# Prologue of the fused attention and FFN kernel: pacing of the staged weight and input feeds, PSUM banks for the bias products, and placement of the constant loads on the GpSimd queue

A Trainium2 kernel in raw Bass for eight cores, reviewed for correctness before it was run.

## The reference

~~~python
import numpy as np
import jax
import jax.numpy as jnp
def _softmax(x, axis=-1):
    return jax.nn.softmax(x, axis=axis)
def _gelu(x):
    return jax.nn.gelu(x, approximate=True)
def _silu(x):
    return jax.nn.silu(x)
def _sigmoid(x):
    return jax.nn.sigmoid(x)
def _layernorm(x, axis=-1, eps=1e-5):
    m = jnp.mean(x, axis=axis, keepdims=True)
    v = jnp.var(x, axis=axis, keepdims=True)
    return (x - m) / jnp.sqrt(v + eps)
def _scatter_add(tgt, idx, src, axis=0):
    return tgt.at[idx].add(src)
def _segment_sum(src, seg, n):
    return jax.ops.segment_sum(src, seg, n)
kernel_name = 'mk_seq_postln_d1_jaxref_1024_c2f0b5'
def setup_inputs(seed: int = 0):
    np.random.seed(seed)
    _w = jnp.asarray
    def _L0_attn_setup():
        import jax, jax.numpy as jnp
        import numpy as np
        import math
        D = 1024
        key = jax.random.key(seed)
        ks = jax.random.split(key, 5)
        B, S = (4, 2048)
        scale = 1.0 / math.sqrt(D)
        x = jax.random.normal(ks[0], (B, S, D), dtype=jnp.float32)
        W_qkv = jax.random.normal(ks[1], (D, 3 * D), dtype=jnp.float32) * scale
        b_qkv = jax.random.normal(ks[2], (3 * D,), dtype=jnp.float32) * 0.01
        W_out = jax.random.normal(ks[3], (D, D), dtype=jnp.float32) * scale
        b_out = jax.random.normal(ks[4], (D,), dtype=jnp.float32) * 0.01
        return {'x': x, 'W_qkv': W_qkv, 'b_qkv': b_qkv, 'W_out': W_out, 'b_out': b_out}
    _L0_attn_in = _L0_attn_setup()
    def _L0_ffn_setup():
        import jax, jax.numpy as jnp
        import numpy as np
        DM, NE, ES, ESZ = (1024, 16, 4, 64)
        BATCH, SEQ = (8, 2048)
        key = jax.random.key(seed)
        k = jax.random.split(key, 5)
        scale = 0.02
        return {'x': jax.random.normal(k[0], (BATCH, SEQ, DM), dtype=jnp.float32), 'controller': jax.random.normal(k[1], (DM, NE, ES), dtype=jnp.float32) * scale, 'f1': jax.random.normal(k[2], (DM, NE, ES, ESZ), dtype=jnp.float32) * scale, 'f2': jax.random.normal(k[3], (NE, ES, ESZ, DM), dtype=jnp.float32) * scale, 'bias': jax.random.normal(k[4], (NE, ES, ESZ), dtype=jnp.float32) * scale}
    _L0_ffn_in = _L0_ffn_setup()
    _d = {
        "L0_attn_x": _L0_attn_in["x"],
        "L0_attn_W_qkv": _L0_attn_in["W_qkv"],
        "L0_attn_b_qkv": _L0_attn_in["b_qkv"],
        "L0_attn_W_out": _L0_attn_in["W_out"],
        "L0_attn_b_out": _L0_attn_in["b_out"],
        "L0_ffn_controller": _L0_ffn_in["controller"],
        "L0_ffn_f1": _L0_ffn_in["f1"],
        "L0_ffn_f2": _L0_ffn_in["f2"],
        "L0_ffn_bias": _L0_ffn_in["bias"],
    }
    _x0 = _d["L0_attn_x"]
    _d["L0_attn_x"] = jax.random.normal(jax.random.fold_in(jax.random.key(seed), 1), (8, 4096, 1024), dtype=_x0.dtype)
    del _x0
    return _d
def reference(L0_attn_x, L0_attn_W_qkv, L0_attn_b_qkv, L0_attn_W_out, L0_attn_b_out, L0_ffn_controller, L0_ffn_f1, L0_ffn_f2, L0_ffn_bias):
    def _L0_attn_ref(x, W_qkv, b_qkv, W_out, b_out):
        import jax, jax.numpy as jnp
        import numpy as np
        import math
        D = 1024
        qkv = x @ W_qkv + b_qkv
        q, k, v = jnp.split(qkv, 3, axis=-1)
        inv_sqrt_d = 1.0 / math.sqrt(D)
        scores = jnp.einsum('bqd,bkd->bqk', q, k) * inv_sqrt_d
        attn = jax.nn.softmax(scores, axis=-1)
        ctx = jnp.einsum('bqk,bkd->bqd', attn, v)
        return ctx @ W_out + b_out
    def _L0_ffn_ref(x, controller, f1, f2, bias):
        import jax, jax.numpy as jnp
        import numpy as np
        DM, NE, ES, ESZ = (1024, 16, 4, 64)
        BATCH, SEQ = (8, 2048)
        ne = controller.shape[1]
        d = x.shape[-1]
        grouped = x.reshape(x.shape[:-2] + (-1, ne, d))
        logits = jnp.einsum('...btd,des->...btes', grouped, controller)
        tie = jnp.linspace(0.0, 1e-06, ne, dtype=logits.dtype).reshape(ne, 1, 1)
        logits = logits + tie
        perm = (logits == jnp.max(logits, axis=-3, keepdims=True)).astype(x.dtype)
        sel = jnp.einsum('...btd,...btes->...besd', grouped, perm)
        inner = jax.nn.relu(jnp.einsum('...besd,desf->...besf', sel, f1) + bias)
        inter = jnp.einsum('...besf,esfd->...besd', inner, f2)
        out = jnp.einsum('...besd,...btes->...btd', inter, perm)
        return out.reshape(x.shape)
    x = L0_attn_x
    x = _layernorm(x + _L0_attn_ref(x, L0_attn_W_qkv, L0_attn_b_qkv, L0_attn_W_out, L0_attn_b_out), axis=-1)
    x = _layernorm(x + _L0_ffn_ref(x, L0_ffn_controller, L0_ffn_f1, L0_ffn_f2, L0_ffn_bias), axis=-1)
    return x
~~~

## The kernel before

This version passed the check below.

Parts that the change does not touch are left out, as marked.

~~~python
import numpy as np
import ml_dtypes
from contextlib import ExitStack
import concourse.bass as bass
import concourse.mybir as mybir
from concourse.bass_utils import run_bass_kernel_spmd
F32 = mybir.dt.float32
BF16 = mybir.dt.bfloat16
AF = mybir.ActivationFunctionType
ALU = mybir.AluOpType
AX = mybir.AxisListType
S = 4096
D = 1024
NC = 8
ES = 64
FW = 64
G = S // 16
NT = S // 128
NH = 2 * NT
SCALE = 1.0 / 32.0
class Line:
    def __init__(self, sem):
        self.sem = sem
        self.n = 0
        self.ops = []
        self.passed = {}
    def wait(self, *tokens):
        for t in tokens:
            if t is not None and t[1] > self.passed.get(t[0], 0):
                self.passed[t[0]] = t[1]
                self.ops.append(("wait", t[0], t[1]))
    def do(self, fn):
        self.ops.append(("do", fn, None))
    def mark(self, fn):
        self.n += 1
        self.ops.append(("mark", fn, self.sem))
        return (self.sem, self.n)
def build_nc():
    nc = bass.Bass("TRN2", target_bir_lowering=False)
    def din(name, shape, dt=F32):
        return nc.dram_tensor(name, shape, dt, kind="ExternalInput").ap()
    x_d = din("x", [S, D])
    xt_d = din("xt", [D, S])
    wqt_d = din("wqt", [D, D])
    wkt_d = din("wkt", [D, D])
    wvt_d = din("wvt", [D, D])
    wo_d = din("wo", [D, D])
    bcol_d = din("bcol", [128, 24])
    bout_d = din("bout_t", [128, D])
    ctrl_d = din("ctrl", [128, NC * 128])
    f1_d = din("f1", [32 * 128, 1024])
    f2_d = din("f2", [ES * FW, D])
    fbias_d = din("fbias_t", [128, 32])
    tie_d = din("tie", [128, 136])
    glmask_d = din("glmask", [128, 8])
    ident_d = din("ident", [128, 128], BF16)
    y_d = nc.dram_tensor("y", [S, D], F32, kind="ExternalOutput").ap()
    hsp_d = nc.dram_tensor("hsp", [S, D], BF16, kind="Internal").ap()
    f1b_d = nc.dram_tensor("f1b", [32 * 128, 1024], BF16, kind="Internal").ap()
    f2b_d = nc.dram_tensor("f2b", [ES * FW, D], BF16, kind="Internal").ap()
    stack = ExitStack()
    def sb(name, shape, dt):
        return stack.enter_context(nc.sbuf_tensor(name, shape, dt))
    A = sb("arenaA", [128, 32768], BF16)
    B = sb("xT", [128, 32768], BF16)
    V = sb("vw", [128, 32768], BF16)
    WC = sb("wcrow", [128, 1024], F32)
    PC = sb("permC", [128, S], BF16)
    CB = sb("ctrlb", [128, NC * 128], BF16)
    IDT = sb("identb", [128, 128], BF16)
    FBT = sb("fbias", [128, 32], F32)
    GLM = sb("glm", [128, 8], F32)
    BC = sb("bcols", [128, 24], F32)
    BCB = sb("bcolsb", [128, 24], BF16)
    UB = sb("ubias", [128, 8], F32)
    SM = sb("small", [128, 64], F32)
    BN = sb("bnbuf", [128, 160], F32)
    PS = stack.enter_context(nc.psum_tensor("ps", [128, 4096], F32))
    def bank(i):
        return PS[:, i * 512:(i + 1) * 512]
    WV, WO, W2, AM = 0, 8192, 16384, 24576
    QP, P, PT, XR, HB, HT, RT = 0, 4096, 6144, 10240, 16384, 18432, 20480
    XRF = A[:, XR:XR + 6144].bitcast(F32)
    LGF = A[:, RT:RT + 544].bitcast(F32)
    LG = LGF[:, 0:128]
    TIE = LGF[:, 128:256]
    PEN = LGF[:, 256:264]
    GMX = LGF[:, 264:272]
    SCR = A[:, RT + 544:RT + 1568]
    PTM = A[:, 22528:24576]
    WQ, WK, STG = 0, 8192, 16384
    STF = V[:, STG:STG + 16384].bitcast(F32)
    CO = PC[:, 0:2048].bitcast(F32)
    BO = PC[:, 2048:4096].bitcast(F32)
    EPS = SM[:, 0:1]
    T, VE, C, GP, SP = Line("sT"), Line("sV"), Line("sC"), Line("sG"), Line("sS")
    chans = {}
    def dma(q, chan, dst, src, **kw):
        chans[chan] = chans.get(chan, 0) + 16
        q.ops.append(("dma", lambda e, d=dst, s=src, k=kw: e.dma_start(d, s, **k), chan))
        return (chan, chans[chan])
    def mm(out, lhsT, rhs, first, last, mark=False, **kw):
        fn = lambda e, o=out, l=lhsT, r=rhs, a=first, z=last, k=kw: e.matmul(o, l, r, start=a, stop=z, **k)
        if mark:
            return T.mark(fn)
        T.do(fn)
    def tpose(out, src, ident):
        return T.mark(lambda e, o=out, s=src, i=ident: e.transpose(o, s, i))
    def act(out, src, func, **kw):
        return C.mark(lambda e, o=out, s=src, f=func, k=kw: e.activation(o, s, f, **k))
    def ve(method, *a, **kw):
        return VE.mark(lambda e, m=method, a=a, k=kw: m(e, *a, **k))
    copy = lambda e, *a, **k: e.tensor_copy(*a, **k)
    tt = lambda e, *a, **k: e.tensor_tensor(*a, **k)
    ts = lambda e, *a, **k: e.tensor_scalar(*a, **k)
    stt = lambda e, *a, **k: e.scalar_tensor_tensor(*a, **k)
    rmax = lambda e, *a, **k: e.reduce_max(*a, **k)
    recip = lambda e, *a, **k: e.reciprocal(*a, **k)
    bns = lambda e, *a, **k: e.bn_stats(*a, **k)
    bna = lambda e, *a, **k: e.bn_aggr(*a, **k)
    mset = lambda e, *a, **k: e.memset(*a, **k)
    d_bc = dma(C, "bc", BC[:], bcol_d)
    t_eps = ve(mset, EPS, 1e-5)
    C.wait(t_eps)
    act(SM[:, 1:2], EPS, AF.Identity)
    VE.wait(d_bc)
    t_bcb = ve(copy, BCB[:], BC[:])
    def rows(src, d, col, width, dst):
        return (src[d * 128:(d + 1) * 128, col:col + width], dst)
    def halves(src, k, half, at, arena):
        return (src[k * 256:(k + 1) * 256, half * 512:half * 512 + 512].rearrange("(t p) c -> p t c", p=128),
                arena[:, at + k * 2048:at + (k + 1) * 2048].rearrange("p (t c) -> p t c", t=2)[:, :, half * 512:half * 512 + 512])
    feeds = []
    for right, left, r_at, l_at, arena in ((wkt_d, wqt_d, WK, WQ, V), (wo_d, wvt_d, WO, WV, A)):
        for k in range(4):
            for d in (2 * k, 2 * k + 1):
                feeds.append(rows(right, d, 0, 1024, arena[:, r_at + d * 1024:r_at + (d + 1) * 1024]))
            feeds.append(halves(left, k, 0, l_at, arena))
        for k in range(4):
            feeds.append(halves(left, k, 1, l_at, arena))
    for b in range(4):
        for c in range(NC):
            feeds.append(rows(xt_d, c, b * 1024, 1024, B[:, c * S + b * 1024:c * S + (b + 1) * 1024]))
    fed = [None] * len(feeds)
    def feed(j):
        src, dst = feeds[j]
        slot = STF[:, (j % 8) * 1024:(j % 8 + 1) * 1024]
        if len(dst.shape) == 3:
            slot = slot.rearrange("p (t c) -> p t c", t=2)
        if j >= 8:
            SP.wait(fed[j - 8])
        landed = dma(SP, "st%d" % (j % 8), slot, src)
        if j % 2 == 0:
            VE.wait(landed)
            fed[j] = ve(copy, dst, slot)
        else:
            C.wait(landed)
            fed[j] = act(dst, slot, AF.Identity)
    bank_free = [None] * 8
    def product(dst, left, right, first_feed, part):
        for d in range(NC):
            T.wait(fed[first_feed + d // 2 * 3 + d % 2], fed[first_feed + (12 + d // 2 if part else d // 2 * 3 + 2)])
            for r in range(4):
                for h in range(2):
                    bk = r * 2 + h
                    if d == 0:
                        T.wait(bank_free[bk])
                    row = part * 4 + r
                    done = mm(bank(bk), left(d)[:, row * 128:(row + 1) * 128],
                              right(d)[:, h * 512:(h + 1) * 512], d == 0, d == NC - 1, mark=True)
                    if d == NC - 1:
                        out = A[:, dst + row * 1024 + h * 512:dst + row * 1024 + (h + 1) * 512]
                        yield bk, done, out
    def evacuate(triples):
        toks = []
        for n, (bk, done, out) in enumerate(triples):
            if n % 2 == 0:
                VE.wait(done)
                bank_free[bk] = ve(copy, out, bank(bk))
            else:
                C.wait(done)
                bank_free[bk] = act(out, bank(bk), AF.Identity)
            toks.append(bank_free[bk])
        return toks
    wk = lambda d: V[:, WK + d * 1024:WK + (d + 1) * 1024]
    wq = lambda d: V[:, WQ + d * 1024:WQ + (d + 1) * 1024]
    wv = lambda d: A[:, WV + d * 1024:WV + (d + 1) * 1024]
    wo = lambda d: A[:, WO + d * 1024:WO + (d + 1) * 1024]
    def feed_to(n):
        while fed_n[0] < n:
            feed(fed_n[0])
            fed_n[0] += 1
    fed_n = [0]
    feed_to(15)
    am_done = evacuate(list(product(AM, wq, wk, 0, 0)))
    feed_to(23)
    am_done += evacuate(list(product(AM, wq, wk, 0, 1)))
    feed_to(27)
    T.wait(t_bcb, bank_free[0], bank_free[1], bank_free[2])
    for m in range(NC):
        for d in range(NC):
            t_u = mm(bank(0)[:, m:m + 1], wk(d)[:, m * 128:(m + 1) * 128], BCB[:, d:d + 1],
                     d == 0, d == NC - 1, mark=(d == NC - 1))
    for h in range(2):
        for d in range(NC):
            t_wc = mm(bank(1 + h), BCB[:, 8 + d:9 + d].broadcast_to([128, 128]),
                      wq(d)[:, h * 512:(h + 1) * 512], d == 0, d == NC - 1, mark=(d == NC - 1))
    VE.wait(t_u)
    t_ub = ve(copy, UB[:], bank(0)[:, 0:8])
    VE.wait(t_wc)
    t_wcs = ve(copy, WC[:], PS[:, 512:3 * 512])
    bank_free[0], bank_free[1], bank_free[2] = t_ub, t_wcs, t_wcs
    feed_to(35)
    GP.wait(fed[30])
    d_bo = dma(GP, "bo", BO, bout_d)
    d_cb = dma(GP, "cb", CB[:], ctrl_d)
    d_id = dma(GP, "id", IDT[:], ident_d)
    d_fb = dma(GP, "fb", FBT[:], fbias_d)
    d_gl = dma(GP, "gl", GLM[:], glmask_d)
    w2_done = evacuate(list(product(W2, wv, wo, 16, 0)))
    feed_to(42)
    w2_done += evacuate(list(product(W2, wv, wo, 16, 1)))
    T.wait(bank_free[0], bank_free[1])
    for h in range(2):
        for d in range(NC):
            t_co = mm(bank(h), BCB[:, 16 + d:17 + d].broadcast_to([128, 128]),
                      wo(d)[:, h * 512:(h + 1) * 512], d == 0, d == NC - 1, mark=(d == NC - 1))
    VE.wait(t_co, d_bo)
    t_co2 = ve(tt, CO, PS[:, 0:1024], BO, ALU.add)
    bank_free[0], bank_free[1] = t_co2, t_co2
    def values(t, bank_of):
        if t % 8 == 0:
            b = t // 8
            T.wait(*[fed[32 + b * 8 + c] for c in range(NC)])
        if t < 12:
            feed_to(min(42 + 2 * (t + 1), 64))
        if t == 16:
            VE.wait(*fed)
        for h in range(2):
            bk = bank_of(h)
            T.wait(bank_free[bk])
            for c in range(NC):
                done = mm(bank(bk), B[:, c * S + t * 128:c * S + (t + 1) * 128],
                          A[:, W2 + c * 1024 + h * 512:W2 + c * 1024 + (h + 1) * 512],
                          c == 0, c == NC - 1, mark=(c == NC - 1))
            VE.wait(done, t_co2)
            bank_free[bk] = ve(tt, V[:, t * 1024 + h * 512:t * 1024 + (h + 1) * 512],
                               bank(bk), CO[:, h * 512:(h + 1) * 512], ALU.add)
        return bank_free[bk], done
    T.wait(*w2_done)
    for t in range(NT - 2):
        values(t, lambda h: (t * 2 + h + 2) % 8)
    cast_tok = [None, None]
    casts = [0]
    def cast_piece(n):
        if n < 32:
            cast_tok[0] = dma(GP, "fc1", f1b_d[n * 128:(n + 1) * 128, :], f1_d[n * 128:(n + 1) * 128, :])
        else:
            m = n - 32
            cast_tok[1] = dma(GP, "fc2", f2b_d[m * 128:(m + 1) * 128, :], f2_d[m * 128:(m + 1) * 128, :])
    XV = lambda i: XRF[:, (i % 3) * 1024:(i % 3 + 1) * 1024]
    HV = lambda i: A[:, HB + (i % 2) * 1024:HB + (i % 2 + 1) * 1024]
    HTV = lambda i: A[:, HT + (i % 2) * 1024:HT + (i % 2 + 1) * 1024]
    def sm(i, k, n=1):
        o = 4 + (i % 2) * 28 + k
        return SM[:, o:o + n]
    x_land = [None] * NT
    xr_free = [None] * NT
    c_tok = [None] * NT
    mx_tok = {}
    nb_tok = {}
    ex_tok = {}
    pt_tok = {}
    ct_tok = {}
    fac_tok = [None] * NT
    w_tok = [None] * NT
    m1_tok = [None] * NT
    m2_tok = [None] * NT
    agg_tok = [None] * NT
    rs_tok = [None] * NT
    h_tok = [None] * NT
    ht_tok = [None] * NT
    hst_tok = [None] * NT
    lgm_tok = [None] * NT
    lg_tok = [None] * NT
    prm_tok = [None] * NT
    ptr_tok = [None] * NT
    ptm_tok = [None] * NT
    d_tie = [None]
    def load_x(i):
        if i < NT:
            SP.wait(xr_free[i - 3] if i >= 3 else t_co)
            x_land[i] = dma(SP, "xr%d" % (i % 3), XV(i), x_d[i * 128:(i + 1) * 128, :])
    q_done = [None]
    def q_block(b):
        for m in range(NC):
            bk = m % 4
            T.wait(bank_free[bk])
            for c in range(NC):
                done = mm(bank(bk), A[:, AM + c * 1024 + m * 128:AM + c * 1024 + (m + 1) * 128],
                          B[:, c * S + b * 512:c * S + (b + 1) * 512], c == 0, c == NC - 1, mark=(c == NC - 1))
            q_done[0] = done
            C.wait(done)
            bank_free[bk] = act(A[:, QP + m * 512:QP + (m + 1) * 512], bank(bk), AF.Identity, bias=UB[:, m:m + 1])
        return bank_free[3]
    def scores(n):
        i, h = n // 2, n % 2
        for kb in range(4):
            T.wait(bank_free[kb])
            for c in range(NC):
                done = mm(bank(kb), A[:, QP + c * 512 + (i % 4) * 128:QP + c * 512 + (i % 4 + 1) * 128],
                          B[:, c * S + h * 2048 + kb * 512:c * S + h * 2048 + (kb + 1) * 512],
                          c == 0, c == NC - 1, mark=(c == NC - 1))
            mx_tok[n, kb] = done
    def maximum(n, kb):
        VE.wait(mx_tok[n, kb])
        mx_tok[n, kb] = ve(rmax, sm(n // 2, kb), bank(kb), AX.X)
    def row_const(i):
        VE.wait(x_land[i], t_wcs, c_tok[i - 1] if i >= 1 else None)
        c_tok[i] = ve(stt, SCR if i else A[:, PT + 2048:PT + 3072], XV(i), 1.0, WC[:], ALU.mult, ALU.mult, accum_out=sm(i, 5))
    def half_bias(n):
        i, h = n // 2, n % 2
        VE.wait(mx_tok[n, 3], ex_tok.get((n - 1, 1)))
        t = ve(rmax, sm(i, 4), sm(i, 0, 4), AX.X)
        VE.wait(t)
        t = ve(tt, sm(i, 6 + h), sm(i, 4), sm(i, 5), ALU.add)
        VE.wait(t)
        nb_tok[n] = ve(ts, sm(i, 8), sm(i, 6 + h), sm(i, 5), -SCALE, ALU.subtract, ALU.mult)
    def exponent(n):
        i, h = n // 2, n % 2
        C.wait(nb_tok[n])
        for p in range(2):
            C.wait(pt_tok.get((n - 1, p)))
            ex_tok[n, p] = act(A[:, P + p * 1024:P + (p + 1) * 1024], PS[:, p * 1024:(p + 1) * 1024], AF.Exp,
                               bias=sm(i, 8), scale=SCALE, accum_out=sm(i, 10 + 2 * h + p))
            bank_free[2 * p] = bank_free[2 * p + 1] = ex_tok[n, p]
    def turn(n):
        for p in range(2):
            SP.wait(ex_tok[n, p], ct_tok.get(n - 2))
            dst = A[:, PT + (n % 2) * 2048 + p * 1024:PT + (n % 2) * 2048 + (p + 1) * 1024].rearrange(
                "p (c r) -> p c r", c=8)
            pt_tok[n, p] = dma(SP, "pt%d" % ((n % 2) * 2 + p), dst, A[:, P + p * 1024:P + (p + 1) * 1024],
                               transpose=True)
    def context(n):
        i, h = n // 2, n % 2
        if n == 0:
            T.wait(t_co_used)
        for kt in range(16):
            if kt % 8 == 0:
                T.wait(pt_tok[n, kt // 8])
            for v in range(2):
                bk = 4 + 2 * h + v
                if kt == 0:
                    T.wait(bank_free[bk])
                done = mm(bank(bk), A[:, PT + (n % 2) * 2048 + kt * 128:PT + (n % 2) * 2048 + (kt + 1) * 128],
                          V[:, (h * 16 + kt) * 1024 + v * 512:(h * 16 + kt) * 1024 + (v + 1) * 512],
                          kt == 0, kt == 15, mark=(kt == 15))
        ct_tok[n] = done
    def weights_of(i):
        VE.wait(nb_tok[2 * i], nb_tok[2 * i + 1])
        t = ve(tt, sm(i, 14), sm(i, 6), sm(i, 7), ALU.max)
        VE.wait(t)
        t = ve(ts, sm(i, 15), sm(i, 14), -SCALE, None, ALU.mult)
        C.wait(t)
        t = act(sm(i, 16, 2), sm(i, 6, 2), AF.Exp, bias=sm(i, 15), scale=SCALE)
        VE.wait(t, ex_tok[2 * i + 1, 1])
        t = ve(tt, sm(i, 18, 2), sm(i, 10, 4).rearrange("p (h t) -> p h t", t=2)[:, :, 0],
               sm(i, 10, 4).rearrange("p (h t) -> p h t", t=2)[:, :, 1], ALU.add)
        VE.wait(t)
        t = ve(tt, sm(i, 18, 2), sm(i, 18, 2), sm(i, 16, 2), ALU.mult)
        VE.wait(t)
        t = ve(tt, sm(i, 20), sm(i, 18), sm(i, 19), ALU.add)
        VE.wait(t)
        t = ve(recip, sm(i, 21), sm(i, 20))
        VE.wait(t)
        w_tok[i] = ve(ts, sm(i, 22, 2), sm(i, 16, 2), sm(i, 21), None, ALU.mult)
    def merge1(i):
        VE.wait(ct_tok[2 * i], w_tok[i], x_land[i])
        m1_tok[i] = ve(stt, XV(i), PS[:, 4 * 512:6 * 512], sm(i, 22), XV(i), ALU.mult, ALU.add)
        bank_free[4] = bank_free[5] = m1_tok[i]
    def merge2(i):
        VE.wait(ct_tok[2 * i + 1], m1_tok[i])
        m2_tok[i] = ve(stt, XV(i), PS[:, 6 * 512:8 * 512], sm(i, 23), XV(i), ALU.mult, ALU.add)
        bank_free[6] = bank_free[7] = m2_tok[i]
    def stats(i):
        VE.wait(m2_tok[i])
        o = (i % 2) * 16
        ve(bns, BN[:, o:o + 6], XV(i)[:, 0:512])
        t = ve(bns, BN[:, o + 6:o + 12], XV(i)[:, 512:1024])
        VE.wait(t)
        agg_tok[i] = ve(bna, BN[:, o + 12:o + 14], BN[:, o:o + 12])
    def rstd(i):
        o = (i % 2) * 16
        C.wait(agg_tok[i], t_eps)
        t = act(BN[:, o + 14:o + 15], BN[:, o + 13:o + 14], AF.Ln, bias=EPS)
        C.wait(t)
        rs_tok[i] = act(BN[:, o + 14:o + 15], BN[:, o + 14:o + 15], AF.Exp, scale=-0.5)
    def normal(i):
        o = (i % 2) * 16
        VE.wait(rs_tok[i], hst_tok[i - 2] if i >= 2 else None, ht_tok[i - 2] if i >= 2 else None)
        h_tok[i] = ve(ts, HV(i), XV(i), BN[:, o + 12:o + 13], BN[:, o + 14:o + 15], ALU.subtract, ALU.mult)
        xr_free[i] = h_tok[i]
    def store_h(i):
        GP.wait(h_tok[i])
        hst_tok[i] = dma(GP, "h%d" % (i % 2), hsp_d[i * 128:(i + 1) * 128, :], HV(i))
        SP.wait(h_tok[i], lgm_tok[i - 2] if i >= 2 else None)
        ht_tok[i] = dma(SP, "ht%d" % (i % 2), HTV(i).rearrange("p (c r) -> p c r", c=8), HV(i), transpose=True)
    def chosen_bank(i):
        return (3, 3) if i == NT - 1 else (6, 4)
    def logits(i):
        bk = chosen_bank(i)[0]
        T.wait(ht_tok[i], bank_free[bk], d_cb)
        for c in range(NC):
            done = mm(bank(bk)[:, 0:128], CB[:, c * 128:(c + 1) * 128], HTV(i)[:, c * 128:(c + 1) * 128],
                      c == 0, c == NC - 1, mark=(c == NC - 1))
        lgm_tok[i] = done
    def choose(i):
        bk = chosen_bank(i)[0]
        VE.wait(lgm_tok[i], d_tie[0])
        t = ve(tt, LG, bank(bk)[:, 0:128], TIE, ALU.add)
        bank_free[bk] = t
        VE.wait(t)
        l3 = LG.rearrange("p (g t) -> p g t", t=16)
        t = ve(rmax, GMX, l3, AX.X)
        VE.wait(t)
        t = ve(tt, GMX, GMX, PEN, ALU.add)
        VE.wait(t, t_co_used)
        prm_tok[i] = ve(tt, PC[:, i * 128:(i + 1) * 128].rearrange("p (g t) -> p g t", t=16), l3,
                        GMX.unsqueeze(2).broadcast_to([128, 8, 16]), ALU.is_equal)
    def turn_perm(i):
        bk = chosen_bank(i)[1]
        T.wait(prm_tok[i], bank_free[bk], d_id)
        ptr_tok[i] = tpose(bank(bk)[:, 0:64].bitcast(BF16), PC[:, i * 128:(i + 1) * 128], IDT[:])
    def keep_perm(i):
        VE.wait(ptr_tok[i])
        bk = chosen_bank(i)[1]
        v = bank(bk)[:, 0:64].bitcast(BF16).rearrange("p (q g e) -> p q e g", q=2, g=2)
        ptm_tok[i] = ve(rmax, PTM[:, i * 64:(i + 1) * 64].rearrange("p (q e) -> p q e", q=2), v, AX.X)
        bank_free[bk] = ptm_tok[i]
    SEL, INN, PB, F1S = 0, 8192, (24576, 16384), 28672
    INP, YS = (0, 16384), 24576
    YF = A[:, YS:YS + 8192].bitcast(F32)
    ST, MV, RS, SH = 32, 128, 144, 152
    hl_tok = {}
    pb_tok = {}
    g_tok = {}
    sel_tok = {}
    f1_ld = [None] * 32
    f1_tok = {}
    f2_ld = []
    in_tok = {}
    s_tok = {}
    inp_tok = {}
# ... lines 454 to 463 left out
    def load_h(k, lo, hi, half):
        SP.wait(mx_tok[NH - 1, 3], pt_tok[NH - 1, 0], pt_tok[NH - 1, 1], *[hst_tok[t] for t in range(lo, hi)])
        cols = slice(half * 512, half * 512 + 512)
        tok = dma(SP, "hl%d" % (k + 10 * half),
                  B[:, lo * 1024:hi * 1024].rearrange("p (t d) -> p t d", d=1024)[:, :, cols],
                  hsp_d[lo * 128:hi * 128, :].rearrange("(t p) d -> p t d", p=128)[:, :, cols])
# ... lines 470 to 472 left out
    def choices(ec, b):
        GP.wait(*[ptm_tok[t] for t in range(b * 8, b * 8 + 8)])
        GP.wait(d_gl, am_free[0])
        if ec == 1:
            GP.wait(hst_tok[NT - 1], hst_tok[NT - 2], ht_tok[NT - 1], ht_tok[NT - 2], lgm_tok[NT - 1])
        if ec >= 2:
            GP.wait(g_tok[(ec - 2) * 8 + 7, 2 * b + 1])
        o = PB[ec % 2] + b * 1024
        dst = A[:, o:o + 1024].rearrange("p (t g e i) -> p t g e i", t=8, g=2, e=16)
        src = PTM[:, b * 512:(b + 1) * 512].rearrange("p (t e) -> p t e", t=8)[:, :, ec * 16:(ec + 1) * 16]
        for g in range(2):
            pb_tok[ec, b] = GP.mark(lambda e, d=dst[:, :, g], s=src, g=g: e.tensor_tensor(
                d, s.unsqueeze(3).broadcast_to([128, 8, 16, 4]),
                GLM[:, g * 4:(g + 1) * 4].unsqueeze(1).unsqueeze(1).broadcast_to([128, 8, 16, 4]), ALU.mult))
    def gather(u, b, q):
        ec, c = u // 8, u % 8
        bk = b % 4 if u >= 3 or b >= 6 else b % 3
        T.wait(bank_free[bk], pb_tok[ec, b // 2])
        for k in range(4):
            t = b * 4 + k
            T.wait(hl_tok[t, c // 4])
            o = PB[ec % 2] + t * 128
            done = mm(bank(bk)[:, k * 128:(k + 1) * 128],
                      B[:, t * 1024 + c * 128:t * 1024 + (c + 1) * 128], A[:, o:o + 128],
                      k == 0, k == 3, mark=(k == 3))
        g_tok[u, b] = done
        src = bank(bk).rearrange("p (t x i) -> p x t i", t=4, i=4)
        o = SEL + (u % 2) * 4096
        dst = A[:, o:o + 4096].rearrange("p (x b t i) -> p x b t i", x=32, b=8, i=4)[:, :, b]
# ... lines 502 to 504 left out
        else:
            tok = ve(copy, dst, src)
        bank_free[bk] = tok
        sel_tok[u, b] = tok
    def load_f1(u):
        SP.wait(am_free[0], cast_tok[0], f1_tok.get((u - 4, True)))
        o = F1S + (u % 4) * 1024
        f1_ld[u] = dma(SP, "f1%d" % (u % 4), A[:, o:o + 1024], f1b_d[u * 128:(u + 1) * 128, :])
    def product1(u, parts=(0, 1)):
        ec, c = u // 8, u % 8
# ... lines 515 to 518 left out
        for pl in range(8):
            if c == 0 and pl % 2 == 0:
                T.wait(bank_free[4 + pl // 2])
            out = PS[:, 2048 + pl * 256:2048 + (pl + 1) * 256].rearrange("p (g n) -> p g n", g=2)
            for r in range(2):
                pos = 4 * (pl // 2) + 2 * r + pl % 2
                done = mm(out[64 * r:64 * r + 64, :, lo:hi], A[:, o + (pl * 2 + r) * 64:o + (pl * 2 + r + 1) * 64],
                          sel[:, :, pos, lo:hi], c == 0 and pl % 2 == 0 and lo == 0, c == 7 and pl % 2 == 1,
                          mark=(pl == 7 and r == 1))
        for k in parts:
            f1_tok[u, k == 1] = done
    def rectify(ec):
        for pl in range(8):
            pr = ec * 8 + pl
            q = C if (pl // 2) % 2 == 0 else VE
            q.wait(f1_tok[ec * 8 + 7, True], d_fb)
            src = PS[:, 2048 + pl * 256:2048 + (pl + 1) * 256].rearrange("p (g b i) -> p g b i", g=2, b=4)
            dst = A[:, INN:INN + 8192].rearrange("p (b r g i) -> p r g b i", b=4, r=32, g=2)[:, pr]
            if q is C:
                tok = act(dst, src, AF.Relu, bias=FBT[:, pr:pr + 1])
            else:
                tok = ve(ts, dst, src, FBT[:, pr:pr + 1], 0.0, ALU.add, ALU.max)
            in_tok[pr] = tok
            bank_free[4 + pl // 2] = tok
    def load_f2(k):
        SP.wait(ct_tok[NH - 1], cast_tok[1])
        f2_ld.append(dma(SP, "f2%d" % k, V[:, k * 4096:(k + 1) * 4096].rearrange("p (r d) -> p r d", d=1024),
                         f2b_d[k * 512:(k + 1) * 512, :].rearrange("(r p) d -> p r d", p=128)))
    def made_in(j, k):
        return (k % (4 if j < 3 else 2)) * 2
    def product2(j, k):
# ... lines 550 to 553 left out
        for m in range(2):
            for h in range(2):
                for r in range(2):
                    pr = h * 16 + 2 * k + m
                    T.wait(f2_ld[pr // 4], in_tok[pr])
                    lo, hi = 64 * r, 64 * r + 64
                    done = mm(PS[64 * h:64 * h + 64, (b0 + r) * 512 + m * 256:(b0 + r) * 512 + (m + 1) * 256],
                              A[lo:hi, INN + b * 2048 + pr * 64:INN + b * 2048 + (pr + 1) * 64],
                              V[lo:hi, pr * 1024 + dq * 256:pr * 1024 + (dq + 1) * 256],
                              m == 0, m == 1, mark=(m == 1 and h == 1 and r == 1))
        s_tok[j, k] = done
    def product2_out(j, k, q):
        b0 = made_in(j, k)
        src = PS[:, b0 * 512:b0 * 512 + 1024].rearrange("p (e d w) -> p d e w", e=4, w=2)
        o = INP[j % 2]
        dst = A[:, o:o + 8192].rearrange("p (d e w) -> p d e w", e=32, w=2)[:, :, 4 * k:4 * k + 4]
# ... lines 570 to 572 left out
        else:
            tok = ve(copy, dst, src)
        bank_free[b0] = bank_free[b0 + 1] = tok
        inp_tok[j, k] = tok
# ... lines 577 to 588 left out
    def hrv(m):
        if m >= 52:
            return A[:, INP[0] + (m - 52) * 512:INP[0] + (m - 51) * 512]
        return WC[:].bitcast(BF16)[:, (m % 4) * 512:(m % 4 + 1) * 512]
    def load_hr(m, q=SP):
        b, i, half, t = place(m)
        q.wait(c_tok[NT - 1], sw_tok[14] if m >= 52 else co_tok[m - 4] if m >= 4 else None)
        hr_ld[m] = dma(q, "hr%d" % (m % 4 if m < 52 else m - 48), hrv(m), hsp_d[t * 128:(t + 1) * 128, half * 512:(half + 1) * 512])
    def combine(m):
        b, i, half, t = place(m)
        bk = summed_in(m)
        T.wait(bank_free[bk], hr_ld[m], sw_tok[m // 8 * 2], sw_tok[m // 8 * 2 + 1])
        mm(bank(bk), IDT[:], hrv(m), True, False)
        vals = B[:, half * 16384:(half + 1) * 16384].rearrange("p (g d k w) -> p g d k w", g=16, k=2, w=2)
        for k in range(4):
            done = mm(bank(bk)[32 * k:32 * k + 32, :], PC[:, t * 128 + k * 32:t * 128 + (k + 1) * 32],
                      vals[:, 2 * i + k // 2, :, k % 2], False, True, mark=(k == 3), tile_position=(0, 32 * k))
        co_tok[m] = done
        if m + 4 < 52:
            load_hr(m + 4)
    def combine_last(m, part):
        b, i, half, t = place(m)
        bk = summed_in(m)
        if part == 0:
            T.wait(bank_free[bk], hr_ld[m], sw_tok[14])
            mm(bank(bk), IDT[:], hrv(m), True, False)
        else:
            T.wait(sw_tok[15])
        vals = B[:, 16384:32768].rearrange("p (g d k w) -> p g d k w", g=16, k=2, w=2)
        for k in range(4):
            done = mm(bank(bk)[32 * k:32 * k + 32, part * 256:(part + 1) * 256],
                      PC[:, t * 128 + k * 32:t * 128 + (k + 1) * 32],
                      vals[:, 2 * i + k // 2, part * 128:(part + 1) * 128, k % 2], False, part == 1,
                      mark=(k == 3), tile_position=(0, 32 * k))
        co_tok[m] = done
    def stats2(m):
# ... lines 625 to 630 left out
        else:
            src = bank(summed_in(m))
        st_tok[m] = ve(bns, BN[:, o:o + 6], src)
        if half:
# ... lines 635 to 658 left out
    def keep_last(m):
        b, i, half, t = place(m)
        C.wait(co_tok[m], y_dma[m - 16])
        po_tok[m] = act(YF[:, i * 512:(i + 1) * 512], bank(summed_in(m)), AF.Identity)
        bank_free[summed_in(m)] = po_tok[m]
    def second_last(m):
# ... lines 665 to 667 left out
        C.wait(sh_last[i // 2 * 2], sw_tok[14] if i < 2 else sw_tok[15])
        po_tok[m] = act(out, bank(summed_in(m)), AF.Identity, scale=BN[:, RS + i:RS + i + 1],
                        bias=BN[:, SH + i:SH + i + 1])
        SP.wait(po_tok[m])
        y_dma[m] = dma(SP, "yb%d" % (m - 54), y_d[t * 128:(t + 1) * 128, 512:1024], out)
    def first_last(m, q):
        b, i, half, t = place(m)
# ... lines 675 to 678 left out
        else:
            VE.wait(rs_last[i // 2 * 2], po_tok[m - 8], st_tok[m - 8])
            tok = ve(ts, first, first, BN[:, MV + i * 2:MV + i * 2 + 1], BN[:, RS + i:RS + i + 1],
                     ALU.subtract, ALU.mult)
        GP.wait(tok)
        y_dma[m - 8] = dma(GP, "ya%d" % i, y_d[t * 128:(t + 1) * 128, 0:512], first)
    def shift2(g):
        b, q = g // 2, g % 2
# ... lines 687 to 691 left out
    def finish2(m):
# ... lines 693 to 695 left out
        if not half:
            C.wait(st_tok[m], y_dma[m - 16] if m >= 16 else f1_tok[31, True])
            po_tok[m] = act(first, bank(bk), AF.Identity)
        else:
            o = MV + i * 2
# ... lines 701 to 707 left out
            C.wait(lgm_tok[NT - 1], s_tok[3, 7], s_tok[7, 7] if b else None)
            po_tok[m] = act(second, bank(bk), AF.Identity, scale=BN[:, RS + i:RS + i + 1], bias=BN[:, SH + i:SH + i + 1])
            SP.wait(po_tok[m])
            y_dma[m] = home_used[place_y] = dma(SP, "yb%d" % (place_y + 20), y_d[t * 128:(t + 1) * 128, 512:1024], second)
            GP.wait(sh_tok[t // 4], po_tok[m - 8])
            first_tok[m] = GP.mark(lambda e, f=first, o=o, i=i: e.tensor_scalar(
                f, f, BN[:, o:o + 1], BN[:, RS + i:RS + i + 1], ALU.subtract, ALU.mult))
            GP.wait(first_tok[m])
            y_dma[m - 8] = dma(GP, "ya%d" % i, y_d[t * 128:(t + 1) * 128, 0:512], first)
        bank_free[bk] = po_tok[m]
    homes = [A[:, INN + k * 1024:INN + (k + 1) * 1024].bitcast(F32) for k in (0, 1)]
    homes += [CB[:].bitcast(F32)]
    homes += [A[:, INN + k * 1024:INN + (k + 1) * 1024].bitcast(F32) for k in (2, 3)]
    home_used = [None] * 5
    homes_taken = [0]
    for i in range(3):
        load_x(i)
    T.wait(t_ub)
    C.wait(t_co, t_ub)
    q_block(0)
    row_const(0)
# ... lines 729 to 737 left out
    SP.wait(v_T)
    d_tie[0] = dma(SP, "tie", LGF[:, 128:264], tie_d)
    for n in range(NH + 2):
        e = n + 1
# ... lines 742 to 777 left out
        if n < NH:
            GP.wait(ct_tok.get(n - 1))
            while casts[0] < min(64, (n + 1) * 64 // 52):
                cast_piece(casts[0])
                casts[0] += 1
# ... lines 783 to 838 left out
    for j in range(16):
# ... lines 840 to 844 left out
        for k in range(8):
# ... lines 846 to 850 left out
            if k == 2 and j > 0:
                swap(j - 1)
                if j == 15:
                    for m in (52, 53, 56, 57):
                        load_hr(m, GP)
            if new and 2 <= k <= 5:
                combine((j - 3) * 4 + k - 2)
# ... lines 858 to 864 left out
    for m in (58, 59, 54, 55, 60, 61, 62, 63):
        load_hr(m, GP)
    for m in range(48, 52):
        finish2(m)
# ... lines 869 to 912 left out
    for c, v in chans.items():
        if c[:2] in ("ya", "yb"):
            (GP if c[1] == "a" else SP).wait((c, v))
    for q in (T, VE, C):
        GP.wait((q.sem, q.n))
    names = [q.sem for q in (T, VE, C, GP, SP)] + list(chans)
    sems = {s: stack.enter_context(nc.semaphore(s)) for s in names}
    def run(q, e):
# ... lines 921 to 930 left out
    with stack:
        block.tensor(lambda e: run(T, e))
        block.vector(lambda e: run(VE, e))
        block.scalar(lambda e: run(C, e))
        block.gpsimd(lambda e: run(GP, e))
        block.sync(lambda e: run(SP, e))
    return nc
def _lay_out(W_qkv, b_qkv, W_out, b_out, controller, f1, f2, fbias):
# ... lines 939 to 946 left out
    tie = np.tile(np.linspace(0.0, 1e-6, 16, dtype=np.float32), (128, 8))
# ... lines 948 to 951 left out
    return {
# ... lines 953 to 955 left out
        "bout_t": cc(np.tile(f32(b_out), (128, 1))),
# ... lines 957 to 979 left out
~~~

## The change

The change retunes the start of the kernel so that weight staging, the two weight products and the value projection overlap better. Staged feeds are issued in slightly smaller batches around each product. The bias row and column products move from banks 0 to 2 to banks 5 to 7, so the next weight product can begin in the low banks without waiting for their copies. The controller, identity, FFN bias and mask loads move behind most of the input feeds, leaving early DMA bandwidth to the weights; only the output bias load stays early.

~~~diff
--- before.py
+++ after.py
@@ -190,37 +190,34 @@
         while fed_n[0] < n:
             feed(fed_n[0])
             fed_n[0] += 1
     fed_n = [0]
-    feed_to(15)
+    feed_to(13)
     am_done = evacuate(list(product(AM, wq, wk, 0, 0)))
     feed_to(23)
     am_done += evacuate(list(product(AM, wq, wk, 0, 1)))
     feed_to(27)
-    T.wait(t_bcb, bank_free[0], bank_free[1], bank_free[2])
+    T.wait(t_bcb, bank_free[5], bank_free[6], bank_free[7])
     for m in range(NC):
         for d in range(NC):
-            t_u = mm(bank(0)[:, m:m + 1], wk(d)[:, m * 128:(m + 1) * 128], BCB[:, d:d + 1],
+            t_u = mm(bank(5)[:, m:m + 1], wk(d)[:, m * 128:(m + 1) * 128], BCB[:, d:d + 1],
                      d == 0, d == NC - 1, mark=(d == NC - 1))
     for h in range(2):
         for d in range(NC):
-            t_wc = mm(bank(1 + h), BCB[:, 8 + d:9 + d].broadcast_to([128, 128]),
+            t_wc = mm(bank(6 + h), BCB[:, 8 + d:9 + d].broadcast_to([128, 128]),
                       wq(d)[:, h * 512:(h + 1) * 512], d == 0, d == NC - 1, mark=(d == NC - 1))
     VE.wait(t_u)
-    t_ub = ve(copy, UB[:], bank(0)[:, 0:8])
+    t_ub = ve(copy, UB[:], bank(5)[:, 0:8])
     VE.wait(t_wc)
-    t_wcs = ve(copy, WC[:], PS[:, 512:3 * 512])
-    bank_free[0], bank_free[1], bank_free[2] = t_ub, t_wcs, t_wcs
-    feed_to(35)
-    GP.wait(fed[30])
+    t_wcs = ve(copy, WC[:], PS[:, 3072:4096])
+    bank_free[5], bank_free[6], bank_free[7] = t_ub, t_wcs, t_wcs
+    feed_to(34)
+    GP.wait(fed[27])
     d_bo = dma(GP, "bo", BO, bout_d)
-    d_cb = dma(GP, "cb", CB[:], ctrl_d)
-    d_id = dma(GP, "id", IDT[:], ident_d)
-    d_fb = dma(GP, "fb", FBT[:], fbias_d)
-    d_gl = dma(GP, "gl", GLM[:], glmask_d)
     w2_done = evacuate(list(product(W2, wv, wo, 16, 0)))
-    feed_to(42)
+    feed_to(39)
     w2_done += evacuate(list(product(W2, wv, wo, 16, 1)))
+    feed_to(41)
     T.wait(bank_free[0], bank_free[1])
     for h in range(2):
         for d in range(NC):
             t_co = mm(bank(h), BCB[:, 16 + d:17 + d].broadcast_to([128, 128]),
@@ -232,9 +229,9 @@
         if t % 8 == 0:
             b = t // 8
             T.wait(*[fed[32 + b * 8 + c] for c in range(NC)])
         if t < 12:
-            feed_to(min(42 + 2 * (t + 1), 64))
+            feed_to(min(41 + 2 * (t + 1), 64))
         if t == 16:
             VE.wait(*fed)
         for h in range(2):
             bk = bank_of(h)
@@ -249,8 +246,13 @@
         return bank_free[bk], done
     T.wait(*w2_done)
     for t in range(NT - 2):
         values(t, lambda h: (t * 2 + h + 2) % 8)
+    GP.wait(fed[61])
+    d_cb = dma(GP, "cb", CB[:], ctrl_d)
+    d_id = dma(GP, "id", IDT[:], ident_d)
+    d_fb = dma(GP, "fb", FBT[:], fbias_d)
+    d_gl = dma(GP, "gl", GLM[:], glmask_d)
     cast_tok = [None, None]
     casts = [0]
     def cast_piece(n):
         if n < 32:
~~~

## The check

The check is the build for the chip, then a run in the instruction-level simulator with its race detector on. The run must end, and the outputs must be finite and agree with the reference within bounds. The ways it can end:

A. it passes
B. a data race: two accesses to the same memory (SBUF, PSUM or DRAM) that nothing orders, a PSUM bank conflict among them
C. a semaphore race: a wait that different increments can meet, or an increment or clear that is not ordered with a wait and can change what the wait sees
D. deadlock or hang: instructions wait on each other for ever, whether the build finds the cycle, the simulator stops, or the run times out
E. NaN or inf turns up in an output or on the way
F. wrong values: finite, but they differ from the reference by more than the check allows
G. a read of memory that was never written or still holds another tile's data, or an access out of bounds
H. the build refuses the kernel: no space, an operand or instruction that the hardware rules do not allow, or a check of the builder such as low-precision accumulation
I. the chip stops the program with an error

## The review, before the run

The main risk is in `Line.wait`. It silently drops a token that is `None`, so a wait on a feed not yet issued becomes no wait at all, and a race follows. Each smaller `feed_to` therefore needs checking against what is waited on after it.

**Feed numbering.** Each weight pair takes 16 feeds: 12 interleaved (two right rows, one left half 0) and then 4 for left half 1. The pairs are 0..15 and 16..31. The transposed input is 32..63, eight per block `b`.

**Feed counts against waits.**
- `feed_to(13)` issues 0..12. Part 0 of the first product waits on 0..11. Safe.
- `feed_to(23)` covers part 1, which needs 12..15. Safe.
- The `u` and `wc` products read only weights that T has already waited for.
- `feed_to(34)` issues up to 33. `GP.wait(fed[27])`, W2 part 0 (16..27) and W2 part 1 (28..31) are all set. Safe.
- `values(0)` waits on `fed[32..39]` before its own `feed_to`. The added `feed_to(41)` has issued up to 40. This margin is one feed: `feed_to(39)` alone would have left `fed[39]` as `None`.
- `values(8)` needs 40..47. Trip 7 fed to 41+16=57. Safe.
- Trip 10 feeds to 63 and trip 11 to min(65,64)=64. `VE.wait(*fed)` at t=16 therefore sees all 64 tokens before VE overwrites the staging half of `V`.

**Staging slots.** Slot `j % 8` is reloaded only after `SP.wait(fed[j - 8])`. Slot parity matches the consuming engine, and each `st` channel has one DMA in flight. Moving feeds between batches does not alter this.

**PSUM banks.**
- T waits on `bank_free[5], bank_free[6], bank_free[7]`, the evacuations of the second product part (C, VE, C), before the bias products.
- `bank(6 + h)` covers banks 6 and 7. `PS[:, 3072:4096]` starts at 6*512 and spans exactly those two. `UB` is copied from `bank(5)[:, 0:8]`.
- VE reads bank 5 while T writes 6 and 7, so there is no bank conflict.
- The tokens are stored back as `bank_free[5..7] = t_ub, t_wcs, t_wcs`. W2 part 0 waits on them when it reaches those banks; banks 0..4 still carry their evacuation tokens.
- The eight column groups of `u` in one bank run one after another, as before. A later start clears bits but not finished data.
- `t_co` in banks 0 and 1 waits on the W2 part 1 evacuations.

**AM evacuation before `q_block`.** No wait on `am_done` appears in the code shown. T's waits on bank tokens 6 (VE) and 7 (C) cover every AM copy, because both engines count in order. That is as strong as before.

**Moved loads.** `CB`, `IDT`, `FBT` and `GLM` have no reader between the old and new place.
- `logits` waits on `d_cb`, `turn_perm` on `d_id`, `rectify` on `d_fb` and `choices` on `d_gl`.
- `combine` reads `IDT` on T, after T's `d_id` wait.
- Each load has its own channel. `CB` still casts fp32 to bf16 on the GpSimd queue, as the Trainium skill's page "DMA: Bandwidth & Descriptors" requires.
- Loading `BO` earlier is harmless. Its half of `PC` has no earlier user, and `VE.wait(t_co, d_bo)` guards the read.

**Deadlock.** Every token waited on in the changed region comes from an operation already created, and each engine runs in creation order. Creation order is thus a valid execution order. `GP.wait(fed[61])` waits on C, and feed 61 is created in `values(10)`, before this wait. The GpSimd weight casts merely start later.

**Values and build.** Operands, shapes and accumulation order are the same apart from bank offsets. No new allocation, channel or instruction form appears.

The least trusted place is the wait on `fed[32..39]` at `values(0)`, and it holds by one feed.

A 94%, B 2%, C 1%, D 1%, E 0.3%, F 0.7%, G 0.5%, H 0.4%, I 0.1%

Forecast: A

## The result

The version passed the check. It also gave the right result on a Trainium2 chip.

## An earlier try

An earlier version of this change failed with a data race:

~~~text
RaceCondition: Single-core race (core 0)
READ(xT) without proper synchronization with prior op WRITE(xT) which is Activation instruction #38, but this READ is only synchronized with Activation instructions through #37.
Prior Instruction I-13000 : ACT Activation out=[dt.bfloat16@xT_set+28672:[[32768, 128], [1, 1024]]] in=[dt.float32@vw_set+15360:[[16384, 128], [1, 1024]], 0, 1, 0] func=ActivationFunctionType.Identity  update:S[sC]++1
Current Instruction I-454 :  PE Matmult out=[dt.float32@ps_set+1024:[[4096, 128], [1, 512]]] in=[dt.bfloat16@arenaA_set+23552:[[32768, 128], [1, 512]], dt.bfloat16@xT_set+28672:[[32768, 128], [1, 128]]] start_tensor_calc=False stop_tensor_calc=True tile_size=(128, 128) tile_position=(0, 0)  update:S[sT]++1
~~~

From that version to this one:

~~~diff
--- before.py
+++ after.py
@@ -210,32 +210,33 @@
     VE.wait(t_wc)
     t_wcs = ve(copy, WC[:], PS[:, 3072:4096])
     bank_free[5], bank_free[6], bank_free[7] = t_ub, t_wcs, t_wcs
     feed_to(34)
     GP.wait(fed[27])
     d_bo = dma(GP, "bo", BO, bout_d)
     w2_done = evacuate(list(product(W2, wv, wo, 16, 0)))
     feed_to(39)
     w2_done += evacuate(list(product(W2, wv, wo, 16, 1)))
+    feed_to(41)
     T.wait(bank_free[0], bank_free[1])
     for h in range(2):
         for d in range(NC):
             t_co = mm(bank(h), BCB[:, 16 + d:17 + d].broadcast_to([128, 128]),
                       wo(d)[:, h * 512:(h + 1) * 512], d == 0, d == NC - 1, mark=(d == NC - 1))
     VE.wait(t_co, d_bo)
     t_co2 = ve(tt, CO, PS[:, 0:1024], BO, ALU.add)
     bank_free[0], bank_free[1] = t_co2, t_co2
     def values(t, bank_of):
         if t % 8 == 0:
             b = t // 8
             T.wait(*[fed[32 + b * 8 + c] for c in range(NC)])
-        if t < 13:
-            feed_to(min(39 + 2 * (t + 1), 64))
+        if t < 12:
+            feed_to(min(41 + 2 * (t + 1), 64))
         if t == 16:
             VE.wait(*fed)
         for h in range(2):
             bk = bank_of(h)
             T.wait(bank_free[bk])
             for c in range(NC):
                 done = mm(bank(bk), B[:, c * S + t * 128:c * S + (t + 1) * 128],
                           A[:, W2 + c * 1024 + h * 512:W2 + c * 1024 + (h + 1) * 512],
                           c == 0, c == NC - 1, mark=(c == NC - 1))
~~~

## Which parts matter

Each of these was run through the same check:

- the change without its part at lines 199 to 202 (from `T.wait(t_bcb, bank_free[0], bank_free[1], bank_free[2])`) of the kernel before: failed with a data race ("PsumBankConflict: PSUM bank conflict (core 0): PE WRITE(ps) and the earlier DVE READ(ps) both use PSUM bank 6, partitions 0-31, and nothing orders them: the earlier instruction is DVE instruction #22 and engine PE is only synchronized with DVE instructions through #20. Two engines may not access one 2048-byte PSUM bank within the same 32-partition quadrant at the same time, reads included and whether or not their bytes overlap (here partitions 0-127 on DVE and 0-127 on PE): the bank is one single-ported RAM per partition and the hardware does not arbitra")
- the change without its part at lines 206 to 223 (from `t_wc = mm(bank(1 + h), BCB[:, 8 + d:9 + d].broadcast_to([128, 128]),`) of the kernel before: failed with a data race ("RaceCondition: Single-core race (core 0) / WRITE(ctrlb) without proper synchronization with prior op WRITE(ctrlb) that updates cb to 16, but this WRITE only waited on cb >= 0. Both are SDMA packets (numbered per (queue, engine) ring, over the whole run, in the order their producers registered them): prior is packets on SWDGE queue 0 (qPoolDynamic) engines 0,1,2,3,4,5,6,7,8,9,10,11,12,13,14,15 (#1 on engine 0); current is packets on SWDGE queue 0 (qPoolDynamic) engines 0,1,2,3,4,5,6,7,8,9,10,11,12,13,14,15 (#5 on engine 0): same ring (engine 0), but no pa")

## Why

The edit changes how many feeds have been issued when T's waits on them are built, and which banks hold the bias products. It also moves four constant loads to a later place in the code. Each of these is taken in turn below.

**Feed depth before `values(0)`.** `Line.wait` skips a token that is `None`. A wait built before its feed is issued therefore becomes no wait at all, and the build says nothing. At t = 0, `T.wait(*[fed[32 + b * 8 + c] for c in range(NC)])` asks for feeds 32 to 39. `feed_to(39)` issues only 0 to 38. The added `feed_to(41)` issues 39 and 40, so all eight tokens exist.

The earlier try decides this. It had `feed_to(39)` and no `feed_to(41)`, and its `feed_to(min(39 + 2 * (t + 1), 64))` ran after the wait. The message counts out to exactly the missing feed:
- xT offset 28672 is 7*4096, which is c = 7 in block 0, feed 39.
- The staging read at 15360 is 8192 + 7*1024, which is slot 7 = 39 % 8.
- 39 is odd, so the writer is an Activation.
- The reader uses arenaA+23552 = 16384 + 7*1024 and ps+1024, which is bank 2. That is t = 0, h = 0, c = 7, the first read of that chunk.

PE was synchronized through Activation #37 and needed #38. `feed_to(40)` would be just enough by count (not run).

Later blocks count out as safe. t = 8 needs feeds 40 to 47, and trip 7 has fed to 41 + 16 = 57. Trip 11 reaches 64, before `VE.wait(*fed)` at t = 16 guards the reuse of the staging half of `V`.

**Banks 5 to 7.** `T.wait(t_bcb, bank_free[5], bank_free[6], bank_free[7])` orders the bias products after the part 1 evacuations. With lines 199 to 202 put back, T waits on banks 0 to 2 while the row product still writes bank 6. The detector then reports "DVE instruction #22" against "only synchronized with DVE instructions through #20".

VE's marks give the same numbers. There are 2 at setup, 7 even feeds in 0..12, 4 evacuations, 5 even feeds in 13..22, and then banks 0, 2, 4, 6 as #19 to #22. Bank 2 is #20 and bank 6 is #22.

The copies follow the move: `bank(5)[:, 0:8]` and `PS[:, 3072:4096]`, with 3072 = 6*512. `bank_free[5], bank_free[6], bank_free[7] = t_ub, t_wcs, t_wcs` then holds back the W2 product in those banks. A left-behind `PS[:, 512:3 * 512]` would have copied the wrong banks (not run).

**Moved constant loads.** Each load must appear once. With lines 206 to 223 put back, the old loads return while the new ones stay. `ctrlb` is then written twice, and the second write "only waited on cb >= 0". The ring numbers agree: bo, cb, id, fb, gl are #0 to #4 and the second cb is #5. This shows that the removal and the insertion belong together.

In the version as it stands, readers wait on the tokens: `T.wait(ht_tok[i], bank_free[bk], d_cb)` in `logits`, `d_id` in `turn_perm`, `d_fb` in `rectify`, `d_gl` in `choices`.

**Not settled.** The second left-out run stopped at the double load, so it does not settle whether its own bank edits and feed depths would have passed. `feed_to(13)`, `feed_to(34)`, `GP.wait(fed[27])` and `GP.wait(fed[61])` were not varied alone. By count, the first product's part 0 needs at most feed 11, the W2 product at most feed 31, and both GP tokens exist when used. Whether the new pacing is faster is not shown.

## On a chip

The version also gave the right result on a Trainium2 chip, but how many runs that was, and whether the new pacing saves time, is not shown. By the Trainium skill's page "PSUM — Partial Sum Buffer", a colliding read near the edge of the overlap can return wrong data without the error being raised, so a chip run that ends without the error does not by itself show that the bank accesses are ordered. The simulator's race detector checks that ordering itself.

## The review in hindsight

The forecast was right. The deciding step was to count the feeds against the wait, knowing that `Line.wait` drops `None`: "`feed_to(39)` alone would have left `fed[39]` as `None`". That is exactly how the earlier try failed, on the c = 7 chunk of block 0, and the review named this place as the least trusted.

The bank argument also held. The review matched `bank_free[5], bank_free[6], bank_free[7]` to the engines C, VE, C, and checked that 3072 is 6*512. The run with the old wait put back failed on bank 6, which confirms that this wait carries the ordering. The remark that each moved load has its own channel and no reader in between was right as well; the left-out run added only that the old copy must go when the new one comes. No real flaw shows.

## What to carry to other kernels

Where a wait helper ignores missing tokens, retuning prefetch depth can delete a wait without any message. For every consumer, compute the highest index it waits on and the number already issued when that line runs, the first trip included. When a product moves to other PSUM banks, move together the wait before it, the slice that copies it out and the free token after it. When a load moves, make sure the old one is gone, since two unordered writes to one buffer are a race even if they carry the same bytes.
